# A change to a kernel

A Trainium2 kernel in Tile for eight cores. Each change is traced through the code before it is run; then its result is given, and at the end why.

## The inputs

From the reference program:

~~~python
kernel_name = 'mk_recurrent_d1_jaxref_r8_3d9e85'
~~~

The reference program's inputs, by name, type and shape, before any split over the cores:

~~~text
L0_attn_x: bfloat16 [8, 512, 128]
L0_attn_norm_w: bfloat16 [128]
L0_attn_norm_b: bfloat16 [128]
L0_attn_Win: bfloat16 [128, 512]
L0_attn_conv_w: bfloat16 [256, 1, 4]
L0_attn_conv_b: bfloat16 [256]
L0_attn_dt_w: bfloat16 [256, 256]
L0_attn_dt_b: bfloat16 [256]
L0_attn_A_log: bfloat16 [256, 64]
L0_attn_D: bfloat16 [256]
L0_attn_Bp: bfloat16 [256, 64]
L0_attn_Cp: bfloat16 [256, 64]
L0_attn_Wout: bfloat16 [256, 128]
L0_ffn_g_shared: bfloat16 [128]
L0_ffn_W1_s: bfloat16 [2, 128, 512]
L0_ffn_b1_s: bfloat16 [2, 512]
L0_ffn_W2_s: bfloat16 [2, 512, 128]
L0_ffn_b2_s: bfloat16 [2, 128]
L0_ffn_g_routed: bfloat16 [128]
L0_ffn_W1_r: bfloat16 [8, 128, 512]
L0_ffn_b1_r: bfloat16 [8, 512]
L0_ffn_W2_r: bfloat16 [8, 512, 128]
L0_ffn_b2_r: bfloat16 [8, 128]
L0_ffn_centroids: bfloat16 [128, 8]
~~~

## The kernel

This version passes the check below.

~~~python
from concourse import mybir
import concourse.bass as bass
ALU = mybir.AluOpType
AF = mybir.ActivationFunctionType
BF = mybir.dt.bfloat16
F32 = mybir.dt.float32
ET = mybir.EngineType
T = 512
NS = 64
NG = NS // 2
EPS_LN = 1e-05
EPS_RMS = 1.1920928955078125e-07
def input_shard_spec():
    return {"L0_attn_x": (("core_a", "core_b", "hbm"), None, None)}
def kernel(tc, ins, outs):
    nc = tc.nc
    v, s, g, pe, sp = nc.vector, nc.scalar, nc.gpsimd, nc.tensor, nc.sync
    out = outs[0]
    def I(n):
        t = ins["L0_" + n]
        return t[tuple(slice(None) for _ in t.shape)]
    with tc.sbuf_pool(name="const", bufs=1) as cp, \
         tc.sbuf_pool(name="work", bufs=1) as wp, \
         tc.tile_pool(name="dram", bufs=1, space=bass.MemoryType.DRAM) as dp, \
         tc.psum_pool(name="psu", bufs=2) as pu, \
         tc.psum_pool(name="psy", bufs=1) as py, \
         tc.psum_pool(name="psm", bufs=2) as pm, \
         tc.manual_schedule(engines={ET.Activation, ET.DVE, ET.Pool, ET.SP, ET.PE}):
        def ct(shape, dt, name):
            return cp.tile(shape, dt, name=name)
        x_t = ct([128, 4, 128], BF, "x_t")
        win = ct([128, 512], BF, "win")
        cwb = ct([128, 256, 4], BF, "cwb")
        alog = ct([128, 2, NS], BF, "alog")
        vec = ct([128, 10], BF, "vec")
        dtw = ct([128, 2, 256], BF, "dtw")
        bpw = ct([128, 2, NS], BF, "bpw")
        cpw = ct([128, 2, NS], BF, "cpw")
        cen = ct([128, 8], BF, "cen")
        wout = ct([128, 2, 128], BF, "wout")
        w1 = ct([128, 10, 512], BF, "w1")
        w2 = ct([128, 10, 4, 128], BF, "w2")
        b1 = ct([128, 10, 4], BF, "b1")
        b2s = ct([2, 128], BF, "b2s")
        b2r = ct([8, 128], BF, "b2r")
        sp.dma_start(out=x_t[:], in_=I("attn_x")[0].rearrange("(p c) d -> p c d", c=4))
        s.dma_start(out=alog[:], in_=I("attn_A_log").rearrange("(h p) s -> p h s", p=128))
        sp.dma_start(out=cwb[:], in_=I("attn_conv_w").rearrange("c o j -> (c o j)")[None, :].to_broadcast([128, 1024]).rearrange("p (c j) -> p c j", j=4))
        sp.dma_start(out=win[:], in_=I("attn_Win"))
        sp.dma_start(out=vec[:, 0:1], in_=I("attn_norm_w")[:, None])
        sp.dma_start(out=vec[:, 1:2], in_=I("attn_norm_b")[:, None])
        sp.dma_start(out=cen[:], in_=I("ffn_centroids"))
        sp.dma_start(out=vec[:, 4:6], in_=I("attn_conv_b").rearrange("(h p) -> p h", p=128))
        sp.dma_start(out=vec[:, 6:8], in_=I("attn_dt_b").rearrange("(h p) -> p h", p=128))
        sp.dma_start(out=dtw[:], in_=I("attn_dt_w").rearrange("(h p) n -> p h n", p=128))
        sp.dma_start(out=bpw[:], in_=I("attn_Bp").rearrange("(h p) s -> p h s", p=128))
        sp.dma_start(out=cpw[:], in_=I("attn_Cp").rearrange("(h p) s -> p h s", p=128))
        sp.dma_start(out=vec[:, 8:10], in_=I("attn_D").rearrange("(h p) -> p h", p=128))
        sp.dma_start(out=vec[:, 2:3], in_=I("ffn_g_shared")[:, None])
        sp.dma_start(out=vec[:, 3:4], in_=I("ffn_g_routed")[:, None])
        sp.dma_start(out=b1[:, 0:2, :], in_=I("ffn_b1_s").rearrange("e (k p) -> p e k", p=128))
        sp.dma_start(out=b1[:, 2:10, :], in_=I("ffn_b1_r").rearrange("e (k p) -> p e k", p=128))
        yps = [py.tile([128, T], F32, name=f"y{h}") for h in range(2)]
        wz = ct([128, T], BF, "wz")
        v.memset(wz[:], 0.0)
        onesm = ct([128, 128], BF, "onesm")
        v.memset(onesm[:], 1.0 / 128.0)
        ones2 = ct([2, 128], BF, "ones2")
        v.memset(ones2[:], 1.0)
        tiny = ct([128, 1], F32, "tiny")
        v.memset(tiny[:], 0.0)
        identf = ct([128, 128], F32, "identf")
        g.memset(identf[:], 1.0)
        g.affine_select(out=identf[:], in_=identf[:], compare_op=ALU.is_equal, fill=0.0, base=0, pattern=[[-1, 128]], channel_multiplier=1)
        ident = ct([128, 128], BF, "ident")
        v.tensor_copy(ident[:], identf[:])
        hT = ct([128, T + 3], BF, "hT")
        g.memset(hT[:, 0:3], 0.0)
        NA = 9
        a_bufs = [ct([128, 2, T], F32, f"a{i}") for i in range(NA)]
        for a in a_bufs:
            g.memset(a[:, :, 0:1], 0.0)
        def dummy(n):
            for _ in range(n):
                pe.matmul(yps[1][:], lhsT=wz[:, 0:128], rhs=wz[:], start=True, stop=True)
        dummy(4)
        aneg = ct([128, 2, NS], F32, "aneg")
        s.activation(aneg[:], alog[:], AF.Exp)
        px = pm.tile([128, T], BF, name="px", tag="mm")
        for c in range(4):
            pe.transpose(px[:, c * 128:(c + 1) * 128], x_t[:, c, :], ident[:])
        dummy(1)
        pcen = pm.tile([128, 8], F32, name="pcen", tag="mm")
        pe.matmul(pcen[:], lhsT=onesm[:], rhs=cen[:], start=True, stop=True)
        dummy(2)
        cenf = ct([128, 8], F32, "cenf")
        cenb = ct([128, 2, 8], BF, "cenb")
        mv = ct([128, 4, 2], F32, "mv")
        sts = [ct([128, v.BN_STATS_DIM], F32, f"st{c}") for c in range(4)]
        for c in range(4):
            v.bn_stats(sts[c][:], x_t[:, c, :])
        for c in range(4):
            v.bn_aggr(mv[:, c, :], sts[c][:])
        rr = ct([128, 3, 4], F32, "rr")
        for k, (m1, a1) in enumerate(((1.0 + EPS_LN, EPS_LN * EPS_LN), (1.0, EPS_LN), (1.0 + EPS_RMS, EPS_LN * EPS_RMS))):
            v.tensor_scalar(rr[:, k, :], mv[:, :, 1], m1, a1, ALU.mult, ALU.add)
        s.activation(rr[:], rr[:], AF.Sqrt)
        s.activation(tiny[:], tiny[:], AF.Exp)
        xT = ct([128, T], BF, "xT")
        v.tensor_copy(xT[:], px[:])
        v.tensor_tensor(cenf[:], cen[:], pcen[:], ALU.subtract)
        v.reciprocal(rr[:], rr[:])
        wconv = ct([128, 4, 256], BF, "wconv")
        for j in range(3):
            g.tensor_tensor(wconv[:, j, :], win[:, 0:256], cwb[:, :, j], ALU.mult)
        g.tensor_scalar_mul(aneg[:], aneg[:], -1.0)
        h0 = ct([128, 4, 128], BF, "h0")
        ptr = pu.tile([128, 4, 128], BF, name="ptr", tag="u")
        for c in range(4):
            v.tensor_scalar(h0[:, c, :], x_t[:, c, :], mv[:, c, 0:1], rr[:, 0, c:c + 1], ALU.subtract, ALU.mult)
            pe.transpose(ptr[:, c, :], h0[:, c, :], ident[:])
        vecf = ct([128, 10], F32, "vecf")
        v.tensor_copy(vecf[:, 0:2], vec[:, 0:2])
        v.tensor_copy(cenb[:, 0, :], cenf[:])
        v.tensor_tensor(wconv[:, 3, :], win[:, 0:256], cwb[:, :, 3], ALU.mult)
        hT_n = hT[:, 3:].rearrange("d (p c) -> d c p", c=4)
        v.tensor_scalar(hT_n[:, 0:2, :], ptr[:, 0:2, :], vecf[:, 0:1], vecf[:, 1:2], ALU.mult, ALU.add)
        s.activation(hT_n[:, 2:4, :], ptr[:, 2:4, :], AF.Identity, bias=vecf[:, 1:2], scale=vecf[:, 0:1])
        v.tensor_tensor(cenb[:, 1, :], cenf[:], cenb[:, 0, :], ALU.subtract)
        rn = ct([128, 4], F32, "rn")
        v.tensor_scalar_mul(rn[:], rr[:, 1, :], -1.0)
        plg = pm.tile([128, 4, 8], F32, name="plg", tag="mm")
        for c in range(4):
            for k in range(2):
                pe.matmul(plg[:, c, :], lhsT=xT[:, c * 128:(c + 1) * 128], rhs=cenb[:, k, :], start=(k == 0), stop=(k == 1))
        dummy(2)
        ex = ct([128, 4, 8], F32, "ex")
        for c in range(4):
            s.activation(ex[:, c, :], plg[:, c, :], AF.Exp, scale=rn[:, c:c + 1])
        s.activation(tiny[:], tiny[:], AF.Silu)
        v.tensor_copy(vecf[:, 4:8], vec[:, 4:8])
        xnb = ct([128, 4, 128], BF, "xnb")
        xs = ct([128, 2, T], BF, "xs")
        xr = ct([128, 4, 128], BF, "xr")
        for c in range(4):
            v.tensor_scalar(xr[:, c, :], x_t[:, c, :], mv[:, c, 0:1], rr[:, 2, c:c + 1], ALU.subtract, ALU.mult)
        for h in range(2):
            p = pm.tile([128, T], F32, name="pxz", tag="mm") if h else pu.tile([128, T], F32, name="pxz", tag="u")
            for j in range(4):
                pe.matmul(p[:], lhsT=wconv[:, j, h * 128:(h + 1) * 128], rhs=hT[:, j:j + T], start=(j == 0), stop=(j == 3))
            s.activation(xs[:, h, :], p[:], AF.Silu, bias=vecf[:, 4 + h:5 + h])
        sc = ct([128, 4, 8], F32, "sc")
        top = ct([128, 4, 8], F32, "top")
        rep = ct([128, 4, 8], F32, "rep")
        gate = ct([128, 4, 8], F32, "gate")
        ssum = ct([128, 4], F32, "ssum")
        gateb = ct([128, 4, 8], BF, "gateb")
        v.tensor_scalar_add(ex[:], ex[:], 1.0)
        v.reciprocal(sc[:], ex[:])
        for c in range(4):
            v.max(out=top[:, c, :], in_=sc[:, c, :])
        v.memset(top[:, :, 2:8], -1.0)
        for c in range(4):
            v.match_replace(out=rep[:, c, :], in_to_replace=top[:, c, :], in_values=sc[:, c, :], imm_value=0.0)
        v.tensor_reduce(out=ssum[:], in_=sc[:], axis=mybir.AxisListType.X, op=ALU.add)
        v.reciprocal(ssum[:], ssum[:])
        v.tensor_tensor(gate[:], sc[:], rep[:], ALU.subtract)
        v.tensor_tensor(gate[:], gate[:], ssum[:, :, None].to_broadcast([128, 4, 8]), ALU.mult)
        dt = ct([128, 2, T], F32, "dt")
        dtx = ct([128, 2, T], BF, "dtx")
        pdt = pu.tile([128, 2, T], F32, name="pdt", tag="u")
        for h in range(2):
            pe.matmul(pdt[:, h, :], lhsT=dtw[:, 0, h * 128:(h + 1) * 128], rhs=xs[:, 0, :], start=True, stop=False)
        for h in range(2):
            pe.matmul(pdt[:, h, :], lhsT=dtw[:, 1, h * 128:(h + 1) * 128], rhs=xs[:, 1, :], start=False, stop=True)
        pb = pm.tile([128, 4, NS], F32, name="pb", tag="mm")
        for c in range(4):
            for k in range(2):
                pe.matmul(pb[:, c, :], lhsT=xs[:, k, c * 128:(c + 1) * 128], rhs=bpw[:, k, :], start=(k == 0), stop=(k == 1))
        pc = pm.tile([NS, T], F32, name="pc", tag="mm")
        for k in range(2):
            pe.matmul(pc[:], lhsT=cpw[:, k, :], rhs=xs[:, k, :], start=(k == 0), stop=(k == 1))
        bT = ct([128, 4, NS], BF, "bT")
        v.tensor_copy(bT[:], pb[:])
        cT = ct([NS, T], BF, "cT")
        v.tensor_copy(cT[:], pc[:])
        dg = ct([128, 2, 128], BF, "dg")
        v.tensor_copy(vecf[:, 8:10], vec[:, 8:10])
        for h in range(2):
            v.tensor_scalar(dg[:, h, :], identf[:], vecf[:, 8 + h:9 + h], None, ALU.mult)
        for h in range(2):
            s.activation(dt[:, h, :], pdt[:, h, :], AF.Softplus, bias=vecf[:, 6 + h:7 + h])
        cd = dp.tile([NS, T], BF, name="cd")
        sp.dma_start(out=cd[:], in_=cT[:])
        NCB = 16
        SB = NS // NCB
        cb = [None] * NCB
        def load_cb(i):
            cb[i] = wp.tile([128, SB, T], BF, name="cb", bufs=6)
            sp.dma_start(out=cb[i][:], in_=cd[i * SB:(i + 1) * SB, :].rearrange("s t -> (s t)")[None, :].to_broadcast([128, SB * T]).rearrange("p (s t) -> p s t", t=T))
        load_cb(0)
        load_cb(1)
        sp.dma_start(out=w1[:, 0:2, :], in_=I("ffn_W1_s").rearrange("e c h -> c e h"))
        sp.dma_start(out=w2[:, 0:2], in_=I("ffn_W2_s").rearrange("e (k p) c -> p (e k) c", p=128).rearrange("p (e k) c -> p e k c", e=2))
        load_cb(2)
        sp.dma_start(out=w1[:, 2:6, :], in_=I("ffn_W1_r")[0:4].rearrange("e c h -> c e h"))
        sp.dma_start(out=w2[:, 2:6], in_=I("ffn_W2_r")[0:4].rearrange("e (k p) c -> p (e k) c", p=128).rearrange("p (e k) c -> p e k c", e=4))
        sp.dma_start(out=w1[:, 6:10, :], in_=I("ffn_W1_r")[4:8].rearrange("e c h -> c e h"))
        load_cb(3)
        sp.dma_start(out=w2[:, 6:10], in_=I("ffn_W2_r")[4:8].rearrange("e (k p) c -> p (e k) c", p=128).rearrange("p (e k) c -> p e k c", e=4))
        load_cb(4)
        load_cb(5)
        sp.dma_start(out=wout[:], in_=I("attn_Wout").rearrange("(h p) n -> p h n", p=128))
        sp.dma_start(out=b2s[:], in_=I("ffn_b2_s"))
        sp.dma_start(out=b2r[:], in_=I("ffn_b2_r"))
        iters = [(gi, h) for gi in range(NG - 3) for h in range(2)] + [(gi, h) for h in range(2) for gi in range(NG - 3, NG)]
        NI = len(iters)
        dBs = {}
        def make_dB(gi):
            dB = wp.tile([128, 4, 2, 128], BF, name="dB", bufs=5)
            g.affine_select(
                out=dB[:], in_=bT[:, :, 2 * gi:2 * gi + 2, None].to_broadcast([128, 4, 2, 128]),
                pattern=[[0, 4], [0, 2], [1, 128]], base=0, channel_multiplier=-1,
                compare_op=ALU.is_equal, fill=0.0)
            dBs[gi] = dB
        def exps(i):
            gi, h = iters[i]
            a = a_bufs[i % NA]
            for q in range(2):
                s.activation(a[:, q, 1:T], dt[:, h, 1:T], AF.Exp, scale=aneg[:, h, 2 * gi + q:2 * gi + q + 1])
        us = {}
        def make_u(i):
            gi, h = iters[i]
            u = pu.tile([128, 2, T], F32, name="u", tag="u")
            for c in range(4):
                for q in range(2):
                    pe.matmul(u[:, q, c * 128:(c + 1) * 128], lhsT=dtxT[:, c, h * 128:(h + 1) * 128], rhs=dBs[gi][:, c, q, :], start=True, stop=True)
            us[i] = u
        hss, prs = {}, {}
        def scan(i):
            hs = wp.tile([128, 2, T], BF, name="hs", bufs=5)
            v.tensor_tensor_scan(hs[:].rearrange("p s t -> p (s t)"), a_bufs[i % NA][:].rearrange("p s t -> p (s t)"), us[i][:].rearrange("p s t -> p (s t)"), 0.0, ALU.mult, ALU.add)
            hss[i] = hs
        def on_dve(i):
            return i % 6 == 5 or i == NI - 1
        def cmul(i):
            gi, h = iters[i]
            pr = wp.tile([128, 2, T], BF, name="pr", bufs=5)
            cs = cb[2 * gi // SB][:, 2 * gi % SB:2 * gi % SB + 2, :]
            (v if on_dve(i) else g).tensor_tensor(pr[:], hss[i][:], cs, ALU.mult)
            prs[i] = pr
        last = {h: max(i for i in range(NI) if iters[i][1] == h) for h in range(2)}
        def yacc(i):
            gi, h = iters[i]
            for q in range(2):
                pe.matmul(yps[h][:], lhsT=ident[:], rhs=prs[i][:, q, :], start=False, stop=(i == last[h] and q == 1))
        b1f = ct([128, 10, 4], F32, "b1f")
        gT = ct([8, T], BF, "gT")
        stage = ct([128, 9, 4, 128], BF, "stage")
        zs = ct([128, 2, T], BF, "zs")
        gf = ct([128, 4, 128], F32, "gf")
        def gates_T():
            p = pm.tile([8, T], BF, name="pgt", tag="mm")
            for c in range(4):
                pe.transpose(p[:, c * 128:(c + 1) * 128], gateb[:, c, :], ident[:])
            s.activation(gT[:], p[:], AF.Copy)
        hids, ups, dns = {}, {}, {}
        def mm1(e, k):
            if k == 0:
                hids[e] = wp.tile([128, 4, T], BF, name="hid", bufs=2)
            p = pm.tile([128, T], F32, name="pup", tag="mm")
            pe.matmul(p[:], lhsT=w1[:, e, k * 128:(k + 1) * 128], rhs=xg[:, 0 if e < 2 else 1, :], start=True, stop=True)
            ups[e, k] = p
        def gelu(e, k):
            s.activation(hids[e][:, k, :], ups[e, k][:], AF.Gelu, bias=b1f[:, e, k:k + 1])
        def mm2(e, c):
            if c == 0 and e != 1:
                dns[e] = pm.tile([128, 4, 128], F32, name="pdn", tag="mm")
            p = dns[0 if e == 1 else e]
            for k in range(4):
                pe.matmul(p[:, c, :], lhsT=hids[e][:, k, c * 128:(c + 1) * 128], rhs=w2[:, e, k, :], start=(k == 0), stop=(k == 3))
        def down(e):
            if e < 2:
                s.activation(stage[:, 0], dns[0][:], AF.Copy)
            else:
                for c in range(4):
                    s.activation(stage[:, e - 1, c, :], dns[e][:, c, :], AF.Copy, scale=gate[:, c, e - 2:e - 1])
        def mm2_shared(c):
            if c == 0:
                dns[0] = pm.tile([128, 4, 128], F32, name="pdn", tag="mm")
            for n, (e, k) in enumerate((e, k) for e in range(2) for k in range(4)):
                pe.matmul(dns[0][:, c, :], lhsT=hids[e][:, k, c * 128:(c + 1) * 128], rhs=w2[:, e, k, :], start=(n == 0), stop=(n == 7))
        def warm():
            pe.matmul(yps[1][:], lhsT=wz[:, 0:128], rhs=wz[:], start=False, stop=False)
        zps = {}
        def mmz(h):
            zps[h] = pm.tile([128, T], F32, name="pz", tag="mm")
            pe.matmul(zps[h][:], lhsT=win[:, 256 + h * 128:256 + (h + 1) * 128], rhs=hT[:, 3:], start=True, stop=True)
        def ff_sum(c):
            if c == 0:
                zps["f"] = pm.tile([128, 4, 128], F32, name="pff", tag="mm")
            p = zps["f"]
            pe.matmul(p[:, c, :], lhsT=ones2[:], rhs=b2s[:], start=True, stop=False)
            pe.matmul(p[:, c, :], lhsT=gT[:, c * 128:(c + 1) * 128], rhs=b2r[:], start=False, stop=False)
            pe.matmul(p[:, c, :], lhsT=ident[:], rhs=xnb[:, c, :], start=False, stop=False)
            for e in range(9):
                pe.matmul(p[:, c, :], lhsT=ident[:], rhs=stage[:, e, c, :], start=False, stop=(e == 8))
        make_dB(0)
        make_dB(1)
        make_dB(2)
        dtxT = ct([128, 4, 256], BF, "dtxT")
        exps(0)
        for h in range(2):
            v.tensor_tensor(dtx[:, h, :], dt[:, h, :], xs[:, h, :], ALU.mult)
            pt = pm.tile([128, 4, 128], BF, name="pt", tag="mm")
            for c in range(4):
                pe.transpose(pt[:, c, :], dtx[:, h, c * 128:(c + 1) * 128], ident[:])
            v.tensor_copy(dtxT[:, :, h * 128:(h + 1) * 128], pt[:])
            if h == 0:
                make_u(0)
        for h in range(2):
            pe.matmul(yps[h][:], lhsT=dg[:, h, :], rhs=xs[:, h, :], start=True, stop=False)
        xg = ct([128, 2, T], BF, "xg")
        xps = []
        def ffn_in():
            xps.append(pm.tile([128, T], BF, name="pxr", tag="mm"))
            for c in range(4):
                pe.transpose(xps[0][:, c * 128:(c + 1) * 128], xr[:, c, :], ident[:])
        v.tensor_copy(vecf[:, 2:4], vec[:, 2:4])
        v.tensor_copy(b1f[:], b1[:])
        v.tensor_copy(gateb[:], gate[:])
        for c in range(4):
            g.tensor_scalar(xnb[:, c, :], x_t[:, c, :], mv[:, c, 0:1], rr[:, 1, c:c + 1], ALU.subtract, ALU.mult)
        SCAN, DMUL, EXPS, PMUL, DB = 2182, 600, 1226, 2073, 1033
        events = []
        def ev(t, fn, *args):
            events.append((t, len(events), fn, args))
        t_scan, t_end, t = [], [], 0
        for i in range(NI):
            t_scan.append(t)
            ev(t, scan, i)
            t += SCAN
            t_end.append(t)
            if on_dve(i):
                ev(t - 1, cmul, i)
                t += DMUL
        t = 0
        nxt_dB = 3
        for i in range(NI):
            if not on_dve(i):
                t = max(t, t_end[i])
                ev(t, cmul, i)
                t += PMUL
                done = t
            else:
                done = t_end[i] + DMUL
            if i != NI - 1:
                ev(max(done, t_scan[min(i + 2, NI - 1)]) + 900, yacc, i)
            if i % 2 == 0 and nxt_dB < NG:
                ev(t - 1, make_dB, nxt_dB)
                nxt_dB += 1
                t += DB
            if i % 4 == 3 and i // 4 + 6 < NCB:
                ev(t, load_cb, i // 4 + 6)
        for i in range(1, NI):
            ev(t_scan[i - 1] + 1, make_u, i)
            if i < NI - 5:
                ev(t_scan[i - 1] + 1100, warm)
        BATCH = {9: (0, 1), 20: (2, 3), 31: (4, 5), 42: (6, 7), 53: (8, 9)}
        t = 0
        pend = []
        ev(3000, ffn_in)
        for k in range(2):
            ev(4500, lambda k=k: s.activation(xg[:, k, :], xps[0][:], AF.Copy, scale=vecf[:, 2 + k:3 + k]))
        ev(7000, gates_T)
        for j in range(1, NI):
            t = max(t, t_end[j - NA] + 100 if j >= NA else 0)
            ev(t, exps, j)
            t += EXPS
            if pend and j >= pend[0][0]:
                ev(t, down, pend[0][1])
                t += 480 if pend[0][1] < 2 else 1000
                pend.pop(0)
            if j in BATCH:
                t += 1283
                for e in BATCH[j]:
                    for k in range(4):
                        ev(t - 520, mm1, e, k)
                        ev(t, gelu, e, k)
                        t += 571
                if j == 9:
                    for c in range(4):
                        ev(t + 500 + 600 * c, mm2_shared, c)
                    pend = [(j + 3, 0)]
                else:
                    for n, e in enumerate(BATCH[j]):
                        for c in range(4):
                            ev(t + 500 + 2300 * n + 500 * c, mm2, e, c)
                    pend = [(j + 2, BATCH[j][0]), (j + 5, BATCH[j][1])]
                if j < NI - 1:
                    t += 1283
        t += 2000
        for _, e in pend:
            ev(t + 500, down, e)
            t += 2300
        t += 1283
        for h in range(2):
            ev(t - 700, mmz, h)
            ev(t, lambda h=h: s.activation(zs[:, h, :], zps[h][:], AF.Silu))
            t += 600
        for c in range(4):
            ev(t + 2200 * c, ff_sum, c)
        ev(t + 8000, lambda: s.activation(gf[:], zps["f"][:], AF.Silu))
        for _, _, fn, args in sorted(events, key=lambda e: e[:2]):
            fn(*args)
        yacc(NI - 1)
        yg = ct([128, 2, T], BF, "yg")
        p = pm.tile([128, 4, 128], F32, name="po", tag="mm")
        ygn = yg[:].rearrange("d h (p c) -> d h c p", c=4)
        for h in range(2):
            v.tensor_tensor(yg[:, h, :], yps[h][:], zs[:, h, :], ALU.mult)
        for c in range(4):
            pe.matmul(p[:, c, :], lhsT=ident[:], rhs=xnb[:, c, :], start=True, stop=False)
            pe.matmul(p[:, c, :], lhsT=ygn[:, 0, c, :], rhs=wout[:, 0, :], start=False, stop=False)
            pe.matmul(p[:, c, :], lhsT=ygn[:, 1, c, :], rhs=wout[:, 1, :], start=False, stop=True)
        mine_f = ct([128, 4, 128], F32, "mine_f")
        mine = [ct([128, 2, 128], BF, f"mine{k}") for k in range(2)]
        every = [ct([128, 8, 256], BF, f"every{k}") for k in range(2)]
        for k in range(2):
            cs = slice(2 * k, 2 * k + 2)
            v.tensor_tensor(mine_f[:, cs, :], p[:, cs, :], gf[:, cs, :], ALU.mult)
            v.tensor_tensor(mine[k][:], mine_f[:, cs, :], x_t[:, cs, :], ALU.add)
        with tc.collective(replica_groups=[list(range(8))], shared_outs=[every[0][:], every[1][:]], sems=2) as cc:
            for k in range(2):
                cc.remote_dma_broadcast_einops(every[k][:], mine[k][:].rearrange("p c d -> p (c d)"), remote_sem=cc.sems[k], repeat="R p f -> S p R f")
            for k in range(2):
                cc.wait_inc(cc.sems[k], 16, acquire=[every[k][:]])
        for k in range(2):
            for r in range(2):
                (sp if r else s).dma_start(out=out[4 * r:4 * r + 4].rearrange("b (p c) d -> p b c d", c=4)[:, :, 2 * k:2 * k + 2, :], in_=every[k][:, 4 * r:4 * r + 4, :].rearrange("p b (c d) -> p b c d", c=2))
~~~

## The check

Each version is built for the chip and then run in the instruction-level simulator with its race detector on. The run must end, and the outputs must be finite and agree with the reference within bounds. A version can fail by a data race, a semaphore race, a deadlock, NaN or inf, wrong values, a read of memory that it has not written, or a refusal by the build. The simulator fills memory that was never written with NaN and refuses most reads of bytes that still belong to an earlier tile. Tile gives a tile its slot at its first write; tiles of one tag take their slots in the order in which the code first writes them, while other ready work may be reordered; a deadlock over slots is found when the kernel is built.

## Change 1, to the kernel above

~~~diff
--- before.py
+++ after.py
@@ -45,11 +45,11 @@
         b2r = ct([8, 128], BF, "b2r")
         sp.dma_start(out=x_t[:], in_=I("attn_x")[0].rearrange("(p c) d -> p c d", c=4))
         s.dma_start(out=alog[:], in_=I("attn_A_log").rearrange("(h p) s -> p h s", p=128))
+        sp.dma_start(out=cen[:], in_=I("ffn_centroids"))
         sp.dma_start(out=cwb[:], in_=I("attn_conv_w").rearrange("c o j -> (c o j)")[None, :].to_broadcast([128, 1024]).rearrange("p (c j) -> p c j", j=4))
         sp.dma_start(out=win[:], in_=I("attn_Win"))
         sp.dma_start(out=vec[:, 0:1], in_=I("attn_norm_w")[:, None])
         sp.dma_start(out=vec[:, 1:2], in_=I("attn_norm_b")[:, None])
-        sp.dma_start(out=cen[:], in_=I("ffn_centroids"))
         sp.dma_start(out=vec[:, 4:6], in_=I("attn_conv_b").rearrange("(h p) -> p h", p=128))
         sp.dma_start(out=vec[:, 6:8], in_=I("attn_dt_b").rearrange("(h p) -> p h", p=128))
         sp.dma_start(out=dtw[:], in_=I("attn_dt_w").rearrange("(h p) n -> p h n", p=128))
@@ -74,25 +74,29 @@
         g.affine_select(out=identf[:], in_=identf[:], compare_op=ALU.is_equal, fill=0.0, base=0, pattern=[[-1, 128]], channel_multiplier=1)
         ident = ct([128, 128], BF, "ident")
         v.tensor_copy(ident[:], identf[:])
+        KW = False
+        mask = ct([128, 32], BF, "mask")
+        v.tensor_copy(mask[:], identf[:, 0:32])
+        for r in range(1, 4):
+            v.tensor_tensor(mask[:], mask[:], identf[:, 32 * r:32 * r + 32], ALU.add)
         hT = ct([128, T + 3], BF, "hT")
         g.memset(hT[:, 0:3], 0.0)
         NA = 9
         a_bufs = [ct([128, 2, T], F32, f"a{i}") for i in range(NA)]
         for a in a_bufs:
             g.memset(a[:, :, 0:1], 0.0)
-        def dummy(n):
+        def dummy(n, cols=T):
             for _ in range(n):
-                pe.matmul(yps[1][:], lhsT=wz[:, 0:128], rhs=wz[:], start=True, stop=True)
+                pe.matmul(yps[1][:, 0:cols], lhsT=wz[:, 0:128], rhs=wz[:, 0:cols], start=True, stop=True)
         dummy(4)
         aneg = ct([128, 2, NS], F32, "aneg")
         s.activation(aneg[:], alog[:], AF.Exp)
         px = pm.tile([128, T], BF, name="px", tag="mm")
         for c in range(4):
             pe.transpose(px[:, c * 128:(c + 1) * 128], x_t[:, c, :], ident[:])
-        dummy(1)
         pcen = pm.tile([128, 8], F32, name="pcen", tag="mm")
         pe.matmul(pcen[:], lhsT=onesm[:], rhs=cen[:], start=True, stop=True)
-        dummy(2)
+        dummy(4)
         cenf = ct([128, 8], F32, "cenf")
         cenb = ct([128, 2, 8], BF, "cenb")
         mv = ct([128, 4, 2], F32, "mv")
@@ -106,34 +110,35 @@
             v.tensor_scalar(rr[:, k, :], mv[:, :, 1], m1, a1, ALU.mult, ALU.add)
         s.activation(rr[:], rr[:], AF.Sqrt)
         s.activation(tiny[:], tiny[:], AF.Exp)
-        xT = ct([128, T], BF, "xT")
-        v.tensor_copy(xT[:], px[:])
-        v.tensor_tensor(cenf[:], cen[:], pcen[:], ALU.subtract)
-        v.reciprocal(rr[:], rr[:])
         wconv = ct([128, 4, 256], BF, "wconv")
         for j in range(3):
             g.tensor_tensor(wconv[:, j, :], win[:, 0:256], cwb[:, :, j], ALU.mult)
         g.tensor_scalar_mul(aneg[:], aneg[:], -1.0)
+        xT = ct([128, T], BF, "xT")
+        vecf = ct([128, 10], F32, "vecf")
+        v.tensor_tensor(cenf[:], cen[:], pcen[:], ALU.subtract)
+        v.tensor_tensor(wconv[:, 3, :], win[:, 0:256], cwb[:, :, 3], ALU.mult)
+        v.tensor_copy(cenb[:, 0, :], cenf[:])
+        v.reciprocal(rr[:], rr[:])
+        v.tensor_tensor(cenb[:, 1, :], cenf[:], cenb[:, 0, :], ALU.subtract)
         h0 = ct([128, 4, 128], BF, "h0")
         ptr = pu.tile([128, 4, 128], BF, name="ptr", tag="u")
         for c in range(4):
             v.tensor_scalar(h0[:, c, :], x_t[:, c, :], mv[:, c, 0:1], rr[:, 0, c:c + 1], ALU.subtract, ALU.mult)
             pe.transpose(ptr[:, c, :], h0[:, c, :], ident[:])
-        vecf = ct([128, 10], F32, "vecf")
+            dummy(1, 256)
+        v.tensor_copy(xT[:], px[:])
         v.tensor_copy(vecf[:, 0:2], vec[:, 0:2])
-        v.tensor_copy(cenb[:, 0, :], cenf[:])
-        v.tensor_tensor(wconv[:, 3, :], win[:, 0:256], cwb[:, :, 3], ALU.mult)
-        hT_n = hT[:, 3:].rearrange("d (p c) -> d c p", c=4)
-        v.tensor_scalar(hT_n[:, 0:2, :], ptr[:, 0:2, :], vecf[:, 0:1], vecf[:, 1:2], ALU.mult, ALU.add)
-        s.activation(hT_n[:, 2:4, :], ptr[:, 2:4, :], AF.Identity, bias=vecf[:, 1:2], scale=vecf[:, 0:1])
-        v.tensor_tensor(cenb[:, 1, :], cenf[:], cenb[:, 0, :], ALU.subtract)
         rn = ct([128, 4], F32, "rn")
         v.tensor_scalar_mul(rn[:], rr[:, 1, :], -1.0)
         plg = pm.tile([128, 4, 8], F32, name="plg", tag="mm")
         for c in range(4):
             for k in range(2):
                 pe.matmul(plg[:, c, :], lhsT=xT[:, c * 128:(c + 1) * 128], rhs=cenb[:, k, :], start=(k == 0), stop=(k == 1))
-        dummy(2)
+        hT_n = hT[:, 3:].rearrange("d (p c) -> d c p", c=4)
+        v.tensor_scalar(hT_n[:, :, 0:64], ptr[:, :, 0:64], vecf[:, 0:1], vecf[:, 1:2], ALU.mult, ALU.add)
+        s.activation(hT_n[:, :, 64:128], ptr[:, :, 64:128], AF.Identity, bias=vecf[:, 1:2], scale=vecf[:, 0:1])
+        dummy(3)
         ex = ct([128, 4, 8], F32, "ex")
         for c in range(4):
             s.activation(ex[:, c, :], plg[:, c, :], AF.Exp, scale=rn[:, c:c + 1])
@@ -166,6 +171,8 @@
         v.reciprocal(ssum[:], ssum[:])
         v.tensor_tensor(gate[:], sc[:], rep[:], ALU.subtract)
         v.tensor_tensor(gate[:], gate[:], ssum[:, :, None].to_broadcast([128, 4, 8]), ALU.mult)
+        for c in range(4):
+            v.tensor_scalar(xnb[:, c, :], x_t[:, c, :], mv[:, c, 0:1], rr[:, 1, c:c + 1], ALU.subtract, ALU.mult)
         dt = ct([128, 2, T], F32, "dt")
         dtx = ct([128, 2, T], BF, "dtx")
         pdt = pu.tile([128, 2, T], F32, name="pdt", tag="u")
@@ -217,11 +224,8 @@
         NI = len(iters)
         dBs = {}
         def make_dB(gi):
-            dB = wp.tile([128, 4, 2, 128], BF, name="dB", bufs=5)
-            g.affine_select(
-                out=dB[:], in_=bT[:, :, 2 * gi:2 * gi + 2, None].to_broadcast([128, 4, 2, 128]),
-                pattern=[[0, 4], [0, 2], [1, 128]], base=0, channel_multiplier=-1,
-                compare_op=ALU.is_equal, fill=0.0)
+            dB = wp.tile([128, 4, 2, 32], BF, name="dB", bufs=5)
+            g.tensor_tensor(dB[:], bT[:, :, 2 * gi:2 * gi + 2, None].to_broadcast([128, 4, 2, 32]), mask[:, None, None, :].to_broadcast([128, 4, 2, 32]), ALU.mult)
             dBs[gi] = dB
         def exps(i):
             gi, h = iters[i]
@@ -233,8 +237,10 @@
             gi, h = iters[i]
             u = pu.tile([128, 2, T], F32, name="u", tag="u")
             for c in range(4):
-                for q in range(2):
-                    pe.matmul(u[:, q, c * 128:(c + 1) * 128], lhsT=dtxT[:, c, h * 128:(h + 1) * 128], rhs=dBs[gi][:, c, q, :], start=True, stop=True)
+                for r in range(4):
+                    rows = slice(32 * r, 32 * r + 32)
+                    for q in range(2):
+                        pe.matmul(u[:, q, c * 128 + 32 * r:c * 128 + 32 * r + 32], lhsT=dtxT[rows, c, h * 128:(h + 1) * 128], rhs=dBs[gi][rows, c, q, :], start=True, stop=True, **({"tile_position": (32 * r, 0)} if KW else {}))
             us[i] = u
         hss, prs = {}, {}
         def scan(i):
@@ -242,7 +248,7 @@
             v.tensor_tensor_scan(hs[:].rearrange("p s t -> p (s t)"), a_bufs[i % NA][:].rearrange("p s t -> p (s t)"), us[i][:].rearrange("p s t -> p (s t)"), 0.0, ALU.mult, ALU.add)
             hss[i] = hs
         def on_dve(i):
-            return i % 6 == 5 or i == NI - 1
+            return i % 15 == 10 or i == NI - 1
         def cmul(i):
             gi, h = iters[i]
             pr = wp.tile([128, 2, T], BF, name="pr", bufs=5)
@@ -329,9 +335,7 @@
         v.tensor_copy(vecf[:, 2:4], vec[:, 2:4])
         v.tensor_copy(b1f[:], b1[:])
         v.tensor_copy(gateb[:], gate[:])
-        for c in range(4):
-            g.tensor_scalar(xnb[:, c, :], x_t[:, c, :], mv[:, c, 0:1], rr[:, 1, c:c + 1], ALU.subtract, ALU.mult)
-        SCAN, DMUL, EXPS, PMUL, DB = 2182, 600, 1226, 2073, 1033
+        SCAN, DMUL, EXPS, PMUL, DB = 2182, 600, 1226, 2073, 550
         events = []
         def ev(t, fn, *args):
             events.append((t, len(events), fn, args))
~~~

### Trace

1. Hunks in order.
 - The `cen` load moves ahead of `cwb` and `win` on the SP queue.
 - `KW = False` and a new `mask` [128,32] BF are added, built on DVE from `identf`. `dummy` gains `cols`.
 - One dummy between `px` and `pcen` goes, and four follow `pcen`.
 - The prologue DVE order changes: `cenf`, `wconv[:, 3]`, `cenb`, `rr`, `h0`/`ptr` (with a 256-column dummy per trip), then `xT`. `hT_n` is split by position, after `plg`, and followed by `dummy(3)`.
 - `xnb` moves from Pool to DVE.
 - `dB` shrinks to [128,4,2,32] and becomes a Pool multiply.
 - `make_u` becomes 32 matmuls of 32 rows by 32 columns into `u` (PSUM tag "u", two banks per tile).
 - `on_dve` becomes `i % 15 == 10 or i == NI - 1`, and `DB` becomes 550.

2. Inputs. `cen` is still written before `pe.matmul(pcen[:], lhsT=onesm[:], rhs=cen[:]...)` is traced. `mask` starts as `identf[:, 0:32]` and adds columns 32..63, 64..95 and 96..127, so mask[p,j] = 1 exactly when p mod 32 = j. `identf` is complete after the Pool `affine_select`, and Tile tracks that dependency. All 64 bytes per partition are written before Pool reads them.

3. Could the moved `xT` copy starve tag "mm" (two buffers)? `px` takes the first, `pcen` the second, and `plg` needs one of the two free again. `v.tensor_copy(xT[:], px[:])` precedes `plg` in the code. It needs only `px` and the earlier DVE work, and the `ptr` transposes do not wait on `plg`. `pcen` is freed by `cenf`. No cycle here.

4. Prologue values. `cenb[:, 0]` follows `cenf`, and `cenb[:, 1]` subtracts it. `rr` is inverted before `h0` and before `rn`. `hT_n` is "d c p" over `hT[:, 3:]`: p 0..63 with c 0..3 covers columns 0..255 after the pad, and p 64..127 covers 256..511. The halves are disjoint and complete. DVE and ACT both read `ptr`'s bank. The Trainium skill's PSUM page counts read against read as a collision, but Tile serialises two engines in the same bank within a tensor. This closes on that tracking.

5. Dummies. `yps[1][:, 0:cols]` with `start=True` precedes `pe.matmul(yps[h][:], lhsT=dg[:, h, :]...start=True...)`, which overwrites all 512 columns. Nothing from the dummies survives.

6. `xnb` is allocated before the router code. `mv` and `rr[:, 1]` are ready by then, and the readers `ff_sum` and the final product come far later. Closed.

7. Values of `u`. dB[p,c,q,j] = bT[p,c,2gi+q]·mask[p,j]. For row group r only p = 32r+j contributes to column c*128+32r+j, giving dtxT[32r+j]·bT[32r+j]. That equals the old diagonal product. c = 0..3 and r = 0..3 cover all 512 columns of each q. Every group is `start=True, stop=True`; a later `start` clears bits only and nothing is accumulated, so the data are right if the writes land.

8. Do the writes land? `u` is [128,2,512] F32: q = 0 is one 2 KiB bank and q = 1 the next. Trip c=0:
 - r=0: rows 0..31, bank q0 columns 0..31, then bank q1.
 - r=1: rows 32..63, bank q0 columns 32..63, then bank q1.
 - r=2 and r=3: rows 64..95 and 96..127 into the same two banks.
 A middle trip c=2 does the same at columns 256..383, and the last, c=3 r=3, at 480..511. `lhsT` has 128 columns, so every write covers all four partition quadrants. The start partitions 0/32/64/96 put the operands in four distinct row tiles. `KW` being False only omits the keyword; the operand starts still name those row groups.

9. Is anything ordering the r=0 write to bank q0 against the r=1 write to bank q0? Between them stands only the r=0 write to bank q1, on the same engine. The skill's TensorE page has row tiles running concurrently, with starts about 4 ns apart, and start and end in program order, which is queue order rather than exclusion. The skill's PSUM page states that different row tiles may not access the same bank at once, that software must synchronise them, and that error 1004 was raised at four or more fp32 columns; here there are 32. Tile gives two TensorE instructions queue order only, and row tiles of one bank are its stated exception. No wait or separate PSUM tile is printed. Alternating q leaves one matmul between same-bank writes, which is no synchronisation. This suspicion stands.

10. Pool operands: both inputs of `g.tensor_tensor(dB[:], ...)` and its output are in SBUF, with free-dimension broadcasts. Legal.

11. Event order with `DB` = 550. Two Pool trips cost 4696 against 4364 on DVE, so lag grows 332 per pair. DVE products fall at 10, 25, 40, 55 and 63. From i=11 (lag 0), the lag is 441 at 13 and 1992 at 24; i=25 resets it. From 26 it reaches 2433 at 39, so `cmul(40)` at +2181 is emitted before `cmul(39)`. Is that a `pr` slot cycle (five buffers)? Tile 40 then reuses the slot of 35, and `yacc(35)` is long emitted; 39 reuses that of 36. No cycle. `hs` lag stays under two scans against five buffers.

12. `dB` at even i makes index 3+i/2 and replaces i/2-2, whose last reader `make_u(i-3)` is emitted earlier. Index 31 is made at i=56, before `make_u(60)`. `load_cb` for i=39 follows `cmul(39)`, the last reader of block 9. The last yaccs remain 60 and 63. SBUF falls: `dB` loses 7680 bytes and `mask` adds 64.

13. Forecast: order, slots, values and space close. The standing fault is step 9, met first at `make_u(0)` and repeated in every iteration: different row tiles write one PSUM bank with nothing between them that excludes overlap. The remaining doubt is whether the simulator's detector counts row tiles or accepts TensorE queue order. A PSUM bank conflict is the likeliest first failure.

Verdict before the run: it fails with a data race (chance of passing: 41 in 100).

### Result

The version failed with a data race.

~~~text
concourse.bass_interp.WorkerRaceCondition: Worker process crashed during simulation: 1 (exit code 1), 2 (exit code 1), 3 (exit code 1), 4 (exit code 1), 5 (exit code 1), 6 (exit code 1), 7 (exit code 1), 8 (exit code 1)
Worker 1 raised bass_rust.PsumBankConflict: PSUM bank conflict (core 0): PE WRITE(u_391) and the earlier PE WRITE(u_391) both use PSUM bank 2, partitions 0-31, and nothing orders them: the earlier instruction is PE instruction #118 and engine PE is only synchronized with PE instructions through #116. PSUM collision: two Tensor Engine matmuls from different row tiles (stationary operands at SBUF partitions 0 and 32, tiling mode 32x128) write the same PSUM bank quadrant (partitions 0-127 and 0-127) without ordering. The PE array runs different row tiles of one tiling mode concurrently; on trn2 t [cut]
Prior Instruction I-392 :  PE Matmult wait:S[Pool_88]>=17 out=[dt.float32@u_391_set:[[1024, 128], [1, 32]]] in=[dt.bfloat16@dB_375_set:[[256, 32], [1, 32]], dt.bfloat16@dtxT_381_set:[[1024, 32], [1, 128]]] start_tensor_calc=True stop_tensor_calc=True tile_size=(32, 128) tile_position=(0, 0) ldweights=False  layer=timed_kernel
Current Instruction I-394 :  PE Matmult out=[dt.float32@u_391_set+32:[[1024, 128], [1, 32]]] in=[dt.bfloat16@dB_375_set+8192:[[256, 32], [1, 32]], dt.bfloat16@dtxT_381_set+32768:[[1024, 32], [1, 128]]] start_tensor_calc=True stop_tensor_calc=True tile_size=(32, 128) tile_position=(32, 0) ldweights=False  layer=timed_kernel
Prior Instruction Traceback:
File "kernel.py", line 326, in kernel
make_u(0)
File "kernel.py", line 243, in make_u
pe.matmul(u[:, q, c * 128 + 32 * r:c * 128 + 32 * r + 32], lhsT=dtxT[rows, c, h * 128:(h + 1) * 128], rhs=dBs[gi][rows, c, q, :], start=True, stop=True, **({"tile_position": (32 * r, 0)} if KW else {}))
~~~

## Why change 1 failed

Another version passed the same check. Against the failing version (the hunks that bear on the fault; one other is left out):

~~~diff
--- before.py
+++ after.py
@@ -74,7 +74,6 @@
         g.affine_select(out=identf[:], in_=identf[:], compare_op=ALU.is_equal, fill=0.0, base=0, pattern=[[-1, 128]], channel_multiplier=1)
         ident = ct([128, 128], BF, "ident")
         v.tensor_copy(ident[:], identf[:])
-        KW = False
         mask = ct([128, 32], BF, "mask")
         v.tensor_copy(mask[:], identf[:, 0:32])
         for r in range(1, 4):
@@ -85,6 +84,8 @@
         a_bufs = [ct([128, 2, T], F32, f"a{i}") for i in range(NA)]
         for a in a_bufs:
             g.memset(a[:, :, 0:1], 0.0)
+        dtxR = ct([128, 4, 4, 256], BF, "dtxR")
+        g.memset(dtxR[:], 0.0)
         def dummy(n, cols=T):
             for _ in range(n):
                 pe.matmul(yps[1][:, 0:cols], lhsT=wz[:, 0:128], rhs=wz[:, 0:cols], start=True, stop=True)
@@ -222,10 +223,18 @@
         sp.dma_start(out=b2r[:], in_=I("ffn_b2_r"))
         iters = [(gi, h) for gi in range(NG - 3) for h in range(2)] + [(gi, h) for h in range(2) for gi in range(NG - 3, NG)]
         NI = len(iters)
+        NF = 3
         dBs = {}
         def make_dB(gi):
-            dB = wp.tile([128, 4, 2, 32], BF, name="dB", bufs=5)
-            g.tensor_tensor(dB[:], bT[:, :, 2 * gi:2 * gi + 2, None].to_broadcast([128, 4, 2, 32]), mask[:, None, None, :].to_broadcast([128, 4, 2, 32]), ALU.mult)
+            if gi < NF:
+                dB = wp.tile([128, 4, 2, 128], BF, name="dBf", bufs=NF)
+                g.affine_select(
+                    out=dB[:], in_=bT[:, :, 2 * gi:2 * gi + 2, None].to_broadcast([128, 4, 2, 128]),
+                    pattern=[[0, 4], [0, 2], [1, 128]], base=0, channel_multiplier=-1,
+                    compare_op=ALU.is_equal, fill=0.0)
+            else:
+                dB = wp.tile([128, 4, 2, 32], BF, name="dB", bufs=5)
+                g.tensor_tensor(dB[:], bT[:, :, 2 * gi:2 * gi + 2, None].to_broadcast([128, 4, 2, 32]), mask[:, None, None, :].to_broadcast([128, 4, 2, 32]), ALU.mult)
             dBs[gi] = dB
         def exps(i):
             gi, h = iters[i]
@@ -236,11 +245,15 @@
         def make_u(i):
             gi, h = iters[i]
             u = pu.tile([128, 2, T], F32, name="u", tag="u")
-            for c in range(4):
-                for r in range(4):
-                    rows = slice(32 * r, 32 * r + 32)
+            if gi < NF:
+                for c in range(4):
                     for q in range(2):
-                        pe.matmul(u[:, q, c * 128 + 32 * r:c * 128 + 32 * r + 32], lhsT=dtxT[rows, c, h * 128:(h + 1) * 128], rhs=dBs[gi][rows, c, q, :], start=True, stop=True, **({"tile_position": (32 * r, 0)} if KW else {}))
+                        pe.matmul(u[:, q, c * 128:(c + 1) * 128], lhsT=dtxT[:, c, h * 128:(h + 1) * 128], rhs=dBs[gi][:, c, q, :], start=True, stop=True)
+            else:
+                for c in range(4):
+                    for r in range(4):
+                        for q in range(2):
+                            pe.matmul(u[:, q, c * 128 + 32 * r:c * 128 + 32 * r + 32], lhsT=dtxR[:, r, c, h * 128:(h + 1) * 128], rhs=dBs[gi][:, c, q, :], start=True, stop=True)
             us[i] = u
         hss, prs = {}, {}
         def scan(i):
@@ -324,6 +337,8 @@
             v.tensor_copy(dtxT[:, :, h * 128:(h + 1) * 128], pt[:])
             if h == 0:
                 make_u(0)
+        for r in range(4):
+            sp.dma_start(out=dtxR[32 * r:32 * r + 32, r], in_=dtxT[32 * r:32 * r + 32])
         for h in range(2):
             pe.matmul(yps[h][:], lhsT=dg[:, h, :], rhs=xs[:, h, :], start=True, stop=False)
         xg = ct([128, 2, T], BF, "xg")
~~~

`make_u` slices both operands with `rows = slice(32 * r, 32 * r + 32)`, so each r becomes a different row tile. In `make_u(0)`, c=0, r=0, q=0 (I-392) writes columns 0..31 of PSUM bank 2 from stationary partition 0. The q=1 matmul lies in between. Then r=1, q=0 (I-394) writes columns 32..63 of the same bank from partition 32. The 128-column `lhsT` makes both cover partitions 0-127. `KW = False` changes nothing: the message shows `tile_position=(32, 0)` anyway.

The deciding rule is in the message and on the Trainium skill's PSUM page: different row tiles may not write one bank at the same time, and software must keep them apart. Queue order does not.

The earlier passing kernel used all 128 rows, hence one row tile. The repair restores that. `dtxR` is zeroed, DMAs copy each 32-row band into its own r, and `make_u` passes `dtxR[:, r, c, ...]` with all rows of `dB`. The zero rows add nothing, so this cures the fault rather than hiding it. The first `NF` groups use the old full-width form.

A chip may fail too: the PSUM page measured error 1004 at four or more fp32 columns per matmul, and here there are 32. This kernel was not run there.

The trace in hindsight. Steps 8 and 9 decided it: the r=0 and r=1 writes to bank q0, with one q1 matmul between, are exactly I-392 and I-394. The cause named is the real one.

Step 11 is false in "Tile 40 then reuses the slot of 35" and "39 reuses that of 36". With `cmul(40)` emitted before `cmul(39)`, 40 is the fortieth `pr` tile and follows the `pr` of 34 by five; 39 follows that of 35. Its conclusion of no cycle is unaffected. The lags 441, 1992 and 2433 recount correctly.

The result settles step 13's doubt: the detector does count row tiles and does not accept TensorE queue order between them. The trace named no second fault.

To carry over. When a full-height matmul is split into slices that start at partitions 0, 32, 64 and 96, check whether slices from different row tiles write the same PSUM bank; the Trainium skill says that needs software synchronisation, and TensorE queue order does not give it.
